# A change to a kernel

A Trainium2 kernel in raw Bass. Each change is traced through the code before it is run; then its result is given, and at the end why.

## The inputs

From the reference program:

~~~python
kernel_name = 'mk_adj_resnorm_d1_adj_512_e4be7f'
_drawn_inputs = setup_inputs
def setup_inputs(seed: int = 0):
    np.random.seed(seed)
    _w = jnp.asarray
    def _rec_inputs():
        import jax
        import jax.numpy as jnp
        _gk = jax.random.key(seed)
        x = 7.22e-05 + 1 * jax.random.normal(jax.random.fold_in(_gk, 1), (16, 1024, 512), jnp.float32)
        _a = jax.random.bernoulli(jax.random.fold_in(_gk, 2), 0.015625, (1024, 1024))
        _a = jnp.logical_or(_a, jnp.swapaxes(_a, -1, -2))
        _a = jnp.logical_or(_a, jnp.eye(1024, dtype=bool))
        _af = _a.astype(jnp.float32)
        adj = _af
        return x, adj
    x, adj = _rec_inputs()
    def _L0_gnn_setup():
        import jax, jax.numpy as jnp
        import numpy as np
        B, N, D = (8, 2048, 512)
        key = jax.random.key(seed)
        k1, k2, k3, k4, k5 = jax.random.split(key, 5)
        neuron_states = jax.random.normal(k1, (B, N, D), dtype=jnp.float32)
        adjacency = jax.random.randint(k2, (N, N), 0, 2).astype(jnp.float32)
        scale = 1.0 / np.sqrt(D)
        Wq = jax.random.normal(k3, (D, D), dtype=jnp.float32) * scale
        Wk = jax.random.normal(k4, (D, D), dtype=jnp.float32) * scale
        Wv = jax.random.normal(k5, (D, D), dtype=jnp.float32) * scale
        return {'neuron_states': neuron_states, 'adjacency': adjacency, 'Wq': Wq, 'Wk': Wk, 'Wv': Wv}
    _L0_gnn_all = _L0_gnn_setup()
    _L0_gnn_in = {k: v for k, v in _L0_gnn_all.items() if k in ('Wq', 'Wk', 'Wv', )}
    del _L0_gnn_all
    return {
        "x": x,
        "adj": adj,
        "L0_gnn_Wq": _L0_gnn_in["Wq"],
        "L0_gnn_Wk": _L0_gnn_in["Wk"],
        "L0_gnn_Wv": _L0_gnn_in["Wv"],
    }
def setup_inputs(seed=0):
    import zlib
    import numpy as np
    out = dict(_drawn_inputs(seed))
    spreads = {}
    factors = {}
    for name, (base, spread) in spreads.items():
        noise = np.random.default_rng([zlib.crc32(name.encode()), seed]).standard_normal(out[name].shape)
        drawn = base * np.exp(spread * noise) if base else spread * noise
        out[name] = jnp.asarray(drawn.astype(out[name].dtype))
    for name, factor in factors.items():
        out[name] = (out[name] * factor).astype(out[name].dtype)
    return out
~~~

## The kernel

This version passes the check below. Parts that the changes do not touch are left out, as marked.

~~~python
from contextlib import ExitStack
import concourse.bass as bass
from concourse import mybir
F32 = mybir.dt.float32
F32R = mybir.dt.float32r
ALU = mybir.AluOpType
ACT = mybir.ActivationFunctionType
AX = mybir.AxisListType
P = 128
BANK = 512
DMA = 16
EPS = 1e-5
X11, X12, X22, S1, S2, S3, S4, X21 = range(8)
B11, B21, B22, T1, T2, T3, T4 = range(7)
LEFT = {1: X11, 2: X12, 3: S4, 4: X22, 5: S1, 6: S2, 7: S3}
RIGHT = {1: B11, 2: B21, 3: B22, 4: T4, 5: T1, 6: T2, 7: T3}
# ... lines 17 to 20 left out
def adjacency_attention_layernorm(nc, x, xT, adj, wq, wk, wvT, a_kept, w_kept, out):
    B, N, D = x.shape
    KD = D // P
    MT = N // P
# ... lines 25 to 30 left out
    COPIES = (P // Q) ** 2
    SQRING = 2
    CRING = 3
    RRING = 4
    with ExitStack() as ctx:
        def sb(name, shape, dt):
            return ctx.enter_context(nc.sbuf_tensor(name, shape, dt))
        def sem(name):
            return ctx.enter_context(nc.semaphore(name))
        x_hi = sb("x_hi", [P, 8, 2, BANK], F32R)
        x_lo = sb("x_lo", [P, 8, 2, BANK], F32R)
        yv = sb("yv", [P, 14 * 2 * BANK], F32R)
        aw = sb("aw", [P, 14 * BANK], F32R)
        rel = sb("rel", [P, MT, N], F32)
        scr = sb("scr", [P, 6, N], F32)
        squares = sb("squares", [P, SQRING, BANK], F32)
        square_sum = sb("square_sum", [P, HALVES, BANK], F32)
        res = sb("res", [P, RRING, D], F32)
        block_sums = sb("block_sums", [P, N // Q], F32)
        quad_sums = sb("quad_sums", [P, MT, P // Q], F32)
        norm2 = sb("norm2", [P, MT], F32)
        rnorm = sb("rnorm", [P, MT], F32)
        minus_half = sb("minus_half", [P, MT], F32)
        stats = sb("stats", [P, 6], F32)
# ... lines 55 to 64 stand in the diff
        a_stored = sem("a_stored")
        w_stored = sem("w_stored")
        a_loaded = sem("a_loaded")
        w_loaded = sem("w_loaded")
        const_set = sem("const_set")
        w_hi_made = sem("w_hi_made")
        w_split = sem("w_split")
# ... lines 72 to 78 stand in the diff
        x_hi_made = sem("x_hi_made")
        x_split = sem("x_split")
        x_sum = sem("x_sum")
        y_done = sem("y_done")
        y_p1 = sem("y_p1")
        y_w = sem("y_w")
        y_q = sem("y_q")
        y_c11 = sem("y_c11")
        y_c12 = sem("y_c12")
        y_c22 = sem("y_c22")
        y_t1 = sem("y_t1")
        y_t2 = sem("y_t2")
        y_t4 = sem("y_t4")
        y_hi_made = [sem(f"y_hi_made{q}") for q in range(7)]
        y_split = [sem(f"y_split{q}") for q in range(7)]
        s_done = sem("s_done")
        s_p1 = sem("s_p1")
        s_u2 = sem("s_u2")
        s_r = sem("s_r")
        s_c22 = sem("s_c22")
        s_c21 = sem("s_c21")
        s_c12 = sem("s_c12")
        s_m11 = sem("s_m11")
# ... lines 102 to 107 left out
        v_hi_made = sem("v_hi_made")
# ... lines 109 to 124 left out
        v_hi = yv[:, 0:8 * BANK].rearrange("p (m e) -> p m e", m=MT)
        v_lo = yv[:, 8 * BANK:16 * BANK].rearrange("p (m e) -> p m e", m=MT)
# ... lines 127 to 135 left out
        x_raw = scr[:, 0:4, :]
# ... lines 137 to 142 left out
        def c11(i):
            return rel[:, i, 0:BANK]
        def c12(i):
            return rel[:, i, BANK:N]
        def c21(i):
            return rel[:, HT + i, 0:BANK]
        def c22(i):
            return rel[:, HT + i, BANK:N]
        y_p1_raw, y_c11_raw, y_b22_raw = [c11(0), c11(1)], [c12(0), c12(1)], [c22(0), c22(1)]
        y_b21_raw, y_t2_raw = [c11(2), c11(3)], [c21(2), c21(3)]
        y_t1_raw, y_t4_raw = [c12(2), c12(3)], [c22(2), c22(3)]
        def adj_of(m, half):
            return scr[:, adj_slot[m], half * BANK:(half + 1) * BANK]
        y_bank = {"a": (bank[0], bank[1]), "b": (bank[2], bank[3]), "c": (bank[4], bank[5])}
        y_into = {1: "a", 2: "a", 3: "a", 4: "b", 5: "b", 6: "c", 7: "c"}
        s_bank = [{"a": (bank[6], bank[7]), "c": (bank[0], bank[1]), "b": (bank[2], bank[3])},
                  {"a": (bank[4], bank[5]), "c": (bank[6], bank[7]), "b": (bank[0], bank[1])}]
        s_into = {1: "a", 2: "a", 3: "b", 5: "b", 4: "c", 6: "c", 7: "c"}
        def v_bank(m):
            return bank[(2 + m) % 8]
# ... lines 163 to 167 left out
        for pair in range(2):
            for block_name in ("m11", "m22", "m21", "m12"):
                square_order += [(block_name, 2 * pair), (block_name, 2 * pair + 1)]
        block_of = {"m11": c11, "m12": c12, "m21": c21, "m22": c22}
        masked_sem = {"m11": s_m11, "m12": s_m12, "m21": s_m21, "m22": s_m22}
# ... lines 173 to 176 left out
        SQUARES = len(square_order)
        xT_v = xT.rearrange("b (k p) n -> b p k n", p=P)
        x_v = x.rearrange("b (t p) d -> b p t d", p=P)
# ... lines 180 to 197 stand in the diff
        @block.sync
        def _(sp):
# ... lines 200 to 224 stand in the diff
            def wait_stored(b, t):
                sp.wait_ge(out_stored[t % RRING], b * (2 * DMA) + (t // RRING + 1) * DMA)
            def batch(b, last):
                sp.wait_ge(x_split, b * 8 + 8)
# ... lines 229 to 234 stand in the diff
                sp.wait_ge(s_m12, b * HT + 2)
                load_adj(7)
                if not last:
                    sp.wait_ge(s_m21, b * HT + HT)
                    sp.wait_ge(s_m22, b * HT + HT)
                    load_x(b + 1)
                    sp.wait_ge(s_m12, b * HT + HT)
                    load_adj(2)
                    load_adj(3)
                    sp.wait_ge(v_done, b * MT + MT)
                    sp.dma_start(aw[:, :].bitcast(F32), a_kept).then_inc(a_loaded, DMA)
                for t in range(MT):
                    store(b, t)
                    if t > 0:
                        wait_stored(b, t - 1)
                        if t - 1 < RRING:
                            load_res(b, t - 1 + RRING)
                        elif not last:
                            load_res(b + 1, t - 1 - RRING)
                wait_stored(b, MT - 1)
                if not last:
                    load_res(b + 1, MT - 1 - RRING)
            with sp.Fori(0, B - 1) as b:
                batch(b, False)
            batch(B - 1, True)
        @block.tensor
        def _(pe):
            def product(bank_ap, pairs, first, ready=None):
                on = not first
                for i, ((l_hi, l_lo), (r_hi, r_lo)) in enumerate(pairs):
                    if ready:
                        pe.wait_ge(*ready[i])
                    pe.matmul(bank_ap, l_hi, r_hi, start=first and i == 0, stop=False, skip_group_check=on)
                    pe.matmul(bank_ap, l_hi, r_lo, start=False, stop=False, skip_group_check=on)
                    mm = pe.matmul(bank_ap, l_lo, r_hi, start=False, stop=i == len(pairs) - 1, skip_group_check=on)
                return mm
            for k in range(KD):
# ... lines 272 to 289 stand in the diff
                        if k == 5:
                            pe.wait_ge(o_taken, b * MT + (2 + j + 1))
                        if k == 6:
                            pe.wait_ge(o_taken, b * MT + (4 + j + 1))
                        if k == 2:
                            pe.wait_ge(y_p1, b * 2 + (j + 1))
                        if k == 4:
                            pe.wait_ge(y_w, b * 2 + (j + 1))
                        if k == 7:
                            pe.wait_ge(y_q, b * 2 + (j + 1))
# ... lines 300 to 306 stand in the diff
            def s_products(b, pair):
                for k in S_ROUNDS:
                    left, right = LEFT[k], RIGHT[k]
                    if pair == 0:
                        pe.wait_ge(y_split[right], b * 2 + 2)
                    for i in (2 * pair, 2 * pair + 1):
                        j = i % 2
                        if k == 1 and pair == 0:
                            pe.wait_ge(o_taken, b * MT + (6 + j + 1))
                        if k == 1 and pair == 1:
                            pe.wait_ge(y_c22, b * 2 + (j + 1))
                        if k == 6 and pair == 0:
                            pe.wait_ge(y_c12, b * 2 + (j + 1))
                        if k == 6 and pair == 1:
                            pe.wait_ge(s_m11, b * HT + (j + 1))
                        if k == 5 and pair == 0:
                            pe.wait_ge(y_split[T3], b * 2 + (j + 1))
                        if k == 5 and pair == 1:
                            pe.wait_ge(s_c21, b * HT + (j + 1))
                        if k == 2:
                            pe.wait_ge(s_p1, b * HT + (i + 1))
                        if k == 7:
                            pe.wait_ge(s_u2, b * HT + (i + 1))
                        if k == 4:
# ... lines 331 to 337 stand in the diff
            def v_products(b):
                pe.wait_ge(w_loaded, b * DMA + DMA)
                for m in range(MT):
                    if m < 2:
                        pe.wait_ge(s_c12, b * HT + (m + 1))
                    elif m < 4:
                        pe.wait_ge(s_m11, b * HT + (m + 1))
                    elif m < 6:
                        pe.wait_ge(s_c21, b * HT + (m - 1))
# ... lines 347 to 353 stand in the diff
            def outputs(b):
                for t in range(MT):
                    c = t % CRING
                    if t < 2:
                        pe.wait_ge(v_split, b * MT + (7 + t))
                    pe.wait_ge(chunk_split, b * MT + (t + 1))
# ... lines 360 to 366 stand in the diff
                y_products(b)
                s_products(b, 0)
                s_products(b, 1)
                v_products(b)
                outputs(b)
            with pe.Fori(0, B) as b:
                batch(b)
# ... lines 374 to 382 stand in the diff
                act.activation(x_hi[:, q, :, :], raw_of[q], ACT.Copy).then_inc(x_hi_made, 1)
            for k in range(KD):
                act.wait_ge(wqk_loaded[k], 2 * DMA)
                act.activation(wq_hi[:, k, :], wq_raw[:, k, :], ACT.Copy).then_inc(w_hi_made, 1)
# ... lines 387 to 440 stand in the diff
                    act.wait_ge(blocks_turned, b * HALVES + (half_of[name] + 1))
                    target = square_sum[:, half_of[name], :]
                else:
# ... lines 444 to 447 left out
            def chunk(b, t):
                if t < CRING:
                    act.wait_ge(s_done, b * S_COUNT + S_COUNT)
                    for masked in (s_m11, s_m22, s_m21, s_m12):
                        act.wait_ge(masked, b * HT + HT)
                else:
                    act.wait_ge(o_done, b * MT + (t - CRING + 1))
# ... lines 455 to 465 stand in the diff
                s_copy(b, 2)
                s_copy(b, 3)
                for name, i in square_order[6:]:
                    square(b, name, i)
                for m in range(MT):
                    v_piece(b, m)
                    if m in (1, 2):
                        chunk(b, m - 1)
                chunk(b, 2)
                if not last:
                    act.wait_ge(v_done, b * MT + MT)
                for t in range(MT):
                    if not last:
                        for q in {0: (X22, X21), 1: (X11, X12), 2: (S1,), 3: (S3,), 4: (S2,), 5: (S4,)}.get(t, ()):
# ... lines 480 to 488 stand in the diff
                dve.wait_ge(x_hi_made, b * 8 + x_place[q])
                dve.tensor_tensor(x_lo[:, q, :, :], raw_of[q], x_hi[:, q, :, :].bitcast(F32),
                                  ALU.subtract).then_inc(x_split, 1)
            for k in range(KD):
                dve.wait_ge(w_hi_made, 2 * k + 1)
                dve.tensor_tensor(wq_lo[:, k, :], wq_raw[:, k, :], wq_hi[:, k, :].bitcast(F32),
                                  ALU.subtract).then_inc(w_split, 1)
                dve.wait_ge(w_hi_made, 2 * k + 2)
                dve.tensor_tensor(wk_lo[:, k, :], wk_raw[:, k, :], wk_hi[:, k, :].bitcast(F32),
# ... lines 498 to 582 stand in the diff
                    dve.tensor_tensor(c21(i), c21(i), adj_of(HT + i, 0), ALU.mult).then_inc(s_m21, 1)
# ... lines 584 to 596 stand in the diff
                dve.tensor_tensor(chunk_lo[t % CRING], rel[:, :, cols(t)], chunk_hi[t % CRING].bitcast(F32),
                                  ALU.subtract).then_inc(chunk_split, 1)
            def norms(b):
# ... lines 600 to 603 left out
                dve.tensor_reduce(block_sums[:, :], squares[:, :, :].rearrange("p h (c q) -> p (h c) q", q=Q),
                                  AX.X, ALU.add).then_inc(blocks_summed, 1)
                dve.wait_ge(blocks_summed, b + 1)
                for to in range(P // Q):
                    for of in range(P // Q):
                        dve.tensor_copy(quad_sums[Q * to:Q * (to + 1), :, of],
                                        block_sums[Q * of:Q * (of + 1), to::P // Q]).then_inc(quads_placed, 1)
                dve.wait_ge(quads_placed, b * COPIES + COPIES)
                dve.tensor_reduce(norm2[:, :], quad_sums[:, :, :], AX.X, ALU.add).then_inc(norm2_made, 1)
            def output(b, t):
                slot = t % RRING
# ... lines 615 to 621 stand in the diff
                dve.drain()
                dve.bn_aggr(mean_var[:, :], stats[:, :]).then_inc(mean_var_made, 1)
                dve.wait_ge(mean_var_made, b * MT + (t + 1))
                dve.tensor_scalar(var_eps[:, :], mean_var[:, 1:2], EPS, None, ALU.add).then_inc(var_made, 1)
            def normalise(b, t):
                slot = t % RRING
# ... lines 628 to 636 stand in the diff
                    if m in (1, 2):
                        chunk(b, m - 1)
                    if m == 3:
                        norms(b)
                chunk(b, 2)
                for t in range(MT):
                    if not last:
                        for q in {0: (X22, X21), 1: (X11, X12), 2: (S1,), 3: (S3,), 4: (S2,), 5: (S4,)}.get(t, ()):
                            x_piece(b + 1, q)
                    output(b, t)
# ... lines 647 to 655 stand in the diff
            pool.sem_inc(o_taken, MT)
            pool.sem_inc(square_added, SQRING)
            pool.sem_inc(blocks_turned, HALVES)
            pool.sem_inc(a_loaded, DMA)
            pool.wait_ge(const_set, 1)
            def x_sum_of(b, q):
                if q == S1:
                    pool.wait_ge(x_split, b * 8 + x_place[X21])
                    pool.tensor_tensor(raw_of[S1], raw_of[X21], raw_of[X22], ALU.add).then_inc(x_sum, 1)
                if q == S3:
                    pool.wait_ge(x_sum, b * 4 + x_sum_place[S1])
                    pool.wait_ge(x_loaded[0], b * DMA + DMA)
                    pool.tensor_tensor(raw_of[S3], raw_of[X11], raw_of[X21], ALU.subtract).then_inc(x_sum, 1)
                if q == S2:
                    pool.wait_ge(x_split, b * 8 + x_place[X11])
                    pool.wait_ge(x_sum, b * 4 + x_sum_place[S3])
                    pool.tensor_tensor(raw_of[S2], raw_of[S1], raw_of[X11], ALU.subtract).then_inc(x_sum, 1)
                if q == S4:
                    pool.wait_ge(x_split, b * 8 + x_place[X12])
                    pool.wait_ge(x_sum, b * 4 + x_sum_place[S2])
# ... lines 676 to 682 stand in the diff
                pool.tensor_tensor(y_t1_raw[j], y_b22_raw[j], y_t2_raw[j], ALU.subtract).then_inc(y_t1, 1)
            def t4_raw(b, j):
                pool.wait_ge(y_c12, b * 2 + (j + 1))
                pool.tensor_tensor(y_t4_raw[j], y_b21_raw[j], y_t2_raw[j], ALU.subtract).then_inc(y_t4, 1)
            def y_lo_piece(b, q, j, source):
                pool.wait_ge(y_hi_made[q], b * 2 + (j + 1))
                pool.tensor_tensor(y_lo[:, q, j, :], source, y_hi[:, q, j, :].bitcast(F32),
                                   ALU.subtract).then_inc(y_split[q], 1)
            def y_blocks(b):
                t1_raw(b, 0)
                t1_raw(b, 1)
                y_lo_piece(b, T1, 0, y_t1_raw[0])
                t4_raw(b, 0)
                y_lo_piece(b, T1, 1, y_t1_raw[1])
                t4_raw(b, 1)
                y_lo_piece(b, T4, 0, y_t4_raw[0])
                y_lo_piece(b, T4, 1, y_t4_raw[1])
            def mask22(b, i):
                pool.wait_ge(adj_loaded[HT + i], b * DMA + DMA)
                pool.wait_ge(s_c22, b * HT + (i + 1))
                pool.tensor_tensor(c22(i), c22(i), adj_of(HT + i, 1), ALU.mult).then_inc(s_m22, 1)
# ... lines 704 to 710 left out
            def s_blocks(b):
                for name, i in square_order:
                    if name == "m22" and i % 2 == 0:
                        mask22(b, i)
                        mask22(b, i + 1)
                    if (name, i) not in firsts:
                        add_square(b, name, i)
# ... lines 718 to 723 left out
            def batch(b, last):
                y_blocks(b)
                s_blocks(b)
                power_norm(b)
                if not last:
                    x_sum_of(b + 1, S1)
                    x_sum_of(b + 1, S3)
                power_var(b, 0)
                if not last:
                    x_sum_of(b + 1, S2)
                power_var(b, 1)
                if not last:
                    x_sum_of(b + 1, S4)
                for t in range(2, MT):
                    power_var(b, t)
# ... lines 739 to 741 left out
def kernel(x, adj, L0_gnn_Wq, L0_gnn_Wk, L0_gnn_Wv):
# ... lines 743 to 758 left out
    w_kept = nc.dram_tensor("w_kept", (P, 8 * BANK), F32).ap()
# ... lines 760 to 763 left out
~~~

## The check

Each version is built for the chip and then run in the instruction-level simulator with its race detector on. The run must end, and the outputs must be finite and agree with the reference within bounds. A version can fail by a data race, a semaphore race, a deadlock, NaN or inf, wrong values, a read of memory that it has not written, or a refusal by the build. The simulator fills memory that was never written with NaN and refuses most reads of bytes that still belong to an earlier tile.

## Change 1, to the kernel above

~~~diff
--- before.py
+++ after.py
@@ -55,10 +55,11 @@
         mean_var = sb("mean_var", [P, 2], F32)
         var_eps = sb("var_eps", [P, 1], F32)
         rstd = sb("rstd", [P, 1], F32)
-        bank = [ctx.enter_context(nc.psum_tensor(f"bank{i}", [P, BANK], F32)) for i in range(8)]
+        banks = ctx.enter_context(nc.psum_tensor("banks", [P, 8, BANK], F32))
+        bank = [banks[:, i, :] for i in range(8)]
         wqk_loaded = [sem(f"wqk_loaded{k}") for k in range(KD)]
         wv_loaded = sem("wv_loaded")
-        x_loaded = [sem(f"x_loaded{d}") for d in range(2)]
+        x_loaded = [sem(f"x_loaded{n}") for n in range(2)]
         adj_loaded = [sem(f"adj_loaded{m}") for m in range(MT)]
         res_loaded = [sem(f"res_loaded{r}") for r in range(RRING)]
         out_stored = [sem(f"out_stored{r}") for r in range(RRING)]
@@ -72,7 +73,7 @@
         wv_hi_made = sem("wv_hi_made")
         wv_split = sem("wv_split")
         a_done = sem("a_done")
-        a_copied = sem("a_copied")
+        a12_copied = sem("a12_copied")
         a_sum = sem("a_sum")
         a_hi_made = sem("a_hi_made")
         a_split = sem("a_split")
@@ -180,18 +181,25 @@
         out_v = out.rearrange("b (t p) d -> b p t d", p=P)
         adj_v = adj.rearrange("(m p) n -> p m n", p=P)
         w_stage = rel[:, :, :].rearrange("p m (a n) -> p (m a) n", n=BANK)
-        wq_raw, wk_raw, wv_raw, a_raw = (w_stage[:, KD * i:KD * (i + 1), :] for i in range(4))
-        split_stage = yv[:, 0:24 * BANK].rearrange("p (i n) -> p i n", n=BANK)
-        wq_hi, wq_lo, wk_hi, wk_lo, wv_hi0, wv_lo0 = (split_stage[:, KD * i:KD * (i + 1), :] for i in range(6))
-        wv_split_stage = yv[:, 16 * BANK:24 * BANK]
+        wq_raw, wv_raw, wk_raw, a_sums = (w_stage[:, KD * i:KD * (i + 1), :] for i in range(4))
+        def staged(first):
+            return yv[:, first * BANK:(first + KD) * BANK].rearrange("p (i n) -> p i n", n=BANK)
+        wq_hi, wv_hi0, wq_lo, wk_hi, wv_lo0, wk_lo = (staged(first) for first in (0, 4, 8, 12, 18, 22))
+        w_kept_v = w_kept.rearrange("p (k n) -> p k n", n=BANK)
         def w_v(w):
             return w.rearrange("(k p) d -> p k d", p=P)
+        A_BANK = 4
         def a_block(d, e):
-            return a_raw[:, 2 * d:2 * d + 2, e * 2 * P:(e + 1) * 2 * P]
-        a_sums = wq_raw.rearrange("p k (h e) -> p (k h) e", h=2)
+            return banks[:, A_BANK + 2 * d:A_BANK + 2 * d + 2, e * 2 * P:(e + 1) * 2 * P]
+        def a_sum_block(i):
+            return a_sums[:, i, :].rearrange("p (d e) -> p d e", d=2)
+        a12_raw = wk_raw[:, 0, :].rearrange("p (d e) -> p d e", d=2)
         a_raw_of = {B11: a_block(0, 0), B21: a_block(1, 0), B22: a_block(1, 1),
-                    T1: a_sums[:, 0:2, :], T2: a_sums[:, 2:4, :], T3: a_sums[:, 4:6, :], T4: a_sums[:, 6:8, :]}
-        A_PIECES = (B11, B21, B22, T1, T3, T2, T4)
+                    T1: a_sum_block(0), T2: a_sum_block(1), T3: a_sum_block(2), T4: a_sum_block(3)}
+        A_PIECES = (B11, T1, B21, T2, T4, T3, B22)
+        A_SUMS = (T1, T3, T2, T4)
+        a_place = {q: i + 1 for i, q in enumerate(A_PIECES)}
+        a_sum_place = {q: i + 1 for i, q in enumerate(A_SUMS)}
         def cols(i):
             return slice(i * P, (i + 1) * P)
         block = ctx.enter_context(nc.Block())
@@ -200,25 +208,26 @@
             def load_adj(m):
                 sp.dma_start(scr[:, adj_slot[m], :], adj_v[:, m, :]).then_inc(adj_loaded[m], DMA)
             def load_x(b):
-                for d in (1, 0):
-                    sp.dma_start(x_raw[:, 2 * d:2 * d + 2, :], xT_v[b, :, 2 * d:2 * d + 2, :]).then_inc(x_loaded[d], DMA)
+                for n in (1, 0):
+                    rows = slice(n * BANK, (n + 1) * BANK)
+                    sp.dma_start(x_raw[:, :, rows], xT_v[b, :, :, rows]).then_inc(x_loaded[n], DMA)
             def load_res(b, t):
                 sp.dma_start(res[:, t % RRING, :], x_v[b, :, t, :]).then_inc(res_loaded[t % RRING], DMA)
             for k in range(KD):
                 sp.dma_start(wq_raw[:, k, :], w_v(wq)[:, k, :]).then_inc(wqk_loaded[k], DMA)
                 sp.dma_start(wk_raw[:, k, :], w_v(wk)[:, k, :]).then_inc(wqk_loaded[k], DMA)
             load_x(0)
-            sp.dma_start(wv_raw, w_v(wvT)).then_inc(wv_loaded, DMA)
+            for h in range(2):
+                sp.dma_start(wv_raw[:, 2 * h:2 * h + 2, :], w_v(wvT)[:, 2 * h:2 * h + 2, :]).then_inc(wv_loaded, DMA)
             load_adj(2)
             load_adj(3)
             for t in range(RRING):
                 load_res(0, t)
-            sp.wait_ge(wv_split, KD)
-            sp.dma_start(w_kept, wv_split_stage.bitcast(F32)).then_inc(w_stored, DMA)
+            sp.wait_ge(wv_split, 2)
+            sp.dma_start(w_kept_v[:, 0:KD, :], wv_hi0.bitcast(F32)).then_inc(w_stored, DMA)
+            sp.dma_start(w_kept_v[:, KD:2 * KD, :], wv_lo0.bitcast(F32)).then_inc(w_stored, DMA)
             sp.wait_ge(a_split, 7)
             sp.dma_start(a_kept, aw[:, :].bitcast(F32)).then_inc(a_stored, DMA)
-            sp.wait_ge(w_stored, DMA)
-            sp.wait_ge(a_stored, DMA)
             def store(b, t):
                 sp.wait_ge(normed, b * MT + (t + 1))
                 sp.dma_start(out_v[b, :, t, :], res[:, t % RRING, :]).then_inc(out_stored[t % RRING], DMA)
@@ -229,6 +238,8 @@
                 for m in (0, 1, 4, 5):
                     load_adj(m)
                 sp.wait_ge(y_done, b * Y_COUNT + Y_COUNT)
+                sp.wait_ge(w_stored, 2 * DMA)
+                sp.wait_ge(a_stored, DMA)
                 sp.dma_start(aw[:, 0:8 * BANK].bitcast(F32), w_kept).then_inc(w_loaded, DMA)
                 sp.wait_ge(s_m12, b * HT + 1)
                 load_adj(6)
@@ -272,18 +283,20 @@
                 pe.wait_ge(w_split, 2 * k + 2)
                 for j in range(KD):
                     l_hi, l_lo = wq_hi[:, k, cols(j)], wq_lo[:, k, cols(j)]
-                    pe.matmul(bank[j][:], l_hi, wk_hi[:, k, :], start=(k == 0), stop=False)
-                    pe.matmul(bank[j][:], l_hi, wk_lo[:, k, :], start=False, stop=False)
-                    mm = pe.matmul(bank[j][:], l_lo, wk_hi[:, k, :], start=False, stop=(k == KD - 1))
+                    into = bank[A_BANK + j]
+                    pe.matmul(into, l_hi, wk_hi[:, k, :], start=(k == 0), stop=False)
+                    pe.matmul(into, l_hi, wk_lo[:, k, :], start=False, stop=False)
+                    mm = pe.matmul(into, l_lo, wk_hi[:, k, :], start=False, stop=(k == KD - 1))
                     if k == KD - 1:
                         mm.then_inc(a_done, 1)
-            pe.wait_ge(a_split, 7)
-            pe.wait_ge(wv_split, KD)
             def y_products(b):
                 pe.wait_ge(a_loaded, b * DMA + DMA)
                 for k in Y_ROUNDS:
                     left, right = LEFT[k], RIGHT[k]
                     pe.wait_ge(x_split, b * 8 + x_place[left])
+                    pe.wait_ge(a_split, a_place[right])
+                    if k == 6:
+                        pe.wait_ge(a_sum, a_sum_place[T3])
                     for j in range(2):
                         if k == 1:
                             pe.wait_ge(o_taken, b * MT + (0 + j + 1))
@@ -300,7 +313,7 @@
                         if k == 3:
                             pe.wait_ge(y_c11, b * 2 + (j + 1))
                             pe.wait_ge(y_split[B11], b * 2 + (j + 1))
-                        product(y_bank[y_into[k]][j][:],
+                        product(y_bank[y_into[k]][j],
                                 [((a_hi[:, right, d, cols(j)], a_lo[:, right, d, cols(j)]),
                                   (x_hi[:, left, d, :], x_lo[:, left, d, :])) for d in range(2)],
                                 k in (1, 5, 6, 3)).then_inc(y_done, 1)
@@ -331,7 +344,7 @@
                             pe.wait_ge(s_r, b * HT + (i + 1))
                         if k == 3:
                             pe.wait_ge(s_c22, b * HT + (i + 1))
-                        product(s_bank[pair][s_into[k]][j][:],
+                        product(s_bank[pair][s_into[k]][j],
                                 [((x_hi[:, left, d, cols(i)], x_lo[:, left, d, cols(i)]),
                                   (y_hi[:, right, d, :], y_lo[:, right, d, :])) for d in range(2)],
                                 k in (1, 6, 5)).then_inc(s_done, 1)
@@ -347,7 +360,7 @@
                     else:
                         pe.wait_ge(s_c12, b * HT + (m - 3))
                     blocks = (X11, X12) if m < HT else (X21, X22)
-                    product(v_bank(m)[:],
+                    product(v_bank(m),
                             [((x_hi[:, blocks[k // 2], k % 2, cols(m % HT)], x_lo[:, blocks[k // 2], k % 2, cols(m % HT)]),
                               (wv_hi[:, k, :], wv_lo[:, k, :])) for k in range(KD)],
                             True).then_inc(v_done, 1)
@@ -360,7 +373,7 @@
                     ready = None
                     if t == 0:
                         ready = [(v_split, b * MT + (m + 1)) for m in range(MT)]
-                    product(bank[t][:],
+                    product(bank[t],
                             [((chunk_hi[c][:, m, :], chunk_lo[c][:, m, :]), (v_hi[:, m, :], v_lo[:, m, :]))
                              for m in range(MT)], True, ready).then_inc(o_done, 1)
             def batch(b):
@@ -374,9 +387,9 @@
         @block.scalar
         def _(act):
             def x_piece(b, q):
-                if q in (X22, X12):
+                if q in (X22, X21):
                     act.wait_ge(x_loaded[1], b * DMA + DMA)
-                elif q in (X21, X11):
+                elif q in (X11, X12):
                     act.wait_ge(x_loaded[0], b * DMA + DMA)
                 else:
                     act.wait_ge(x_sum, b * 4 + x_sum_place[q])
@@ -387,54 +400,59 @@
                 act.activation(wk_hi[:, k, :], wk_raw[:, k, :], ACT.Copy).then_inc(w_hi_made, 1)
             for q in (X22, X21, X11, X12):
                 x_piece(0, q)
-            for j in range(KD):
-                act.wait_ge(a_done, j + 1)
-                act.activation(a_raw[:, j, :], bank[j][:], ACT.Copy).then_inc(a_copied, 1)
-            for i, q in enumerate(A_PIECES):
-                if q in (T1, T2, T3, T4):
-                    act.wait_ge(a_sum, {T1: 1, T3: 2, T2: 3, T4: 4}[q])
+            def wv_hi_piece(h):
+                act.wait_ge(wv_loaded, 2 * DMA)
+                act.activation(wv_hi0[:, 2 * h:2 * h + 2, :], wv_raw[:, 2 * h:2 * h + 2, :], ACT.Copy).then_inc(wv_hi_made, 1)
+            def a_hi_piece(q):
+                if q in A_SUMS:
+                    act.wait_ge(a_sum, a_sum_place[q])
                 else:
-                    act.wait_ge(a_copied, KD)
+                    act.wait_ge(a_done, 2 if q == B11 else KD)
                 act.activation(a_hi[:, q, :, :], a_raw_of[q], ACT.Copy).then_inc(a_hi_made, 1)
-            for q in (S1, S3):
-                x_piece(0, q)
-            act.wait_ge(wv_loaded, DMA)
-            for k in range(KD):
-                act.activation(wv_hi0[:, k, :], wv_raw[:, k, :], ACT.Copy).then_inc(wv_hi_made, 1)
-            for q in (S2, S4):
-                x_piece(0, q)
-            act.wait_ge(w_stored, DMA)
+            x_piece(0, S1)
+            wv_hi_piece(0)
+            wv_hi_piece(1)
+            act.wait_ge(a_done, 2)
+            act.activation(a12_raw, a_block(0, 1), ACT.Copy).then_inc(a12_copied, 1)
+            for q in (B11, T1, B21):
+                a_hi_piece(q)
+            x_piece(0, S3)
+            a_hi_piece(T2)
             def y_hi_piece(b, q, j, source):
                 act.activation(y_hi[:, q, j, :], source, ACT.Copy).then_inc(y_hi_made[q], 1)
-            def y_blocks(b):
+            def y_first(b):
                 for j in range(2):
                     act.wait_ge(y_done, y_count(b, 1, j))
-                    act.activation(y_p1_raw[j], y_bank["a"][j][:], ACT.Copy).then_inc(y_p1, 1)
+                    act.activation(y_p1_raw[j], y_bank["a"][j], ACT.Copy).then_inc(y_p1, 1)
+            def y_blocks(b, first):
                 for j in range(2):
                     act.wait_ge(y_done, y_count(b, 2, j))
-                    act.activation(y_c11_raw[j], y_bank["a"][j][:], ACT.Copy).then_inc(y_c11, 1)
-                    y_hi_piece(b, B11, j, y_bank["a"][j][:])
+                    act.activation(y_c11_raw[j], y_bank["a"][j], ACT.Copy).then_inc(y_c11, 1)
+                    y_hi_piece(b, B11, j, y_bank["a"][j])
                 for j in range(2):
                     act.wait_ge(y_done, y_count(b, 4, j))
-                    y_hi_piece(b, T3, j, y_bank["b"][j][:])
+                    y_hi_piece(b, T3, j, y_bank["b"][j])
                 for j in range(2):
                     act.wait_ge(y_t2, b * 2 + (j + 1))
                     y_hi_piece(b, T2, j, y_t2_raw[j])
+                if first:
+                    act.wait_ge(w_stored, 2 * DMA)
                 for j in range(2):
                     act.wait_ge(y_c22, b * 2 + (j + 1))
                     y_hi_piece(b, B22, j, y_b22_raw[j])
                 for j in range(2):
-                    act.wait_ge(y_t1, b * 2 + (j + 1))
-                    y_hi_piece(b, T1, j, y_t1_raw[j])
                     act.wait_ge(y_c12, b * 2 + (j + 1))
                     y_hi_piece(b, B21, j, y_b21_raw[j])
+            def y_t1_block(b, j):
+                act.wait_ge(y_t1, b * 2 + (j + 1))
+                y_hi_piece(b, T1, j, y_t1_raw[j])
             def y_last_block(b):
                 for j in range(2):
                     act.wait_ge(y_t4, b * 2 + (j + 1))
                     y_hi_piece(b, T4, j, y_t4_raw[j])
             def s_copy(b, i):
                 act.wait_ge(s_done, s_count(b, 1, i))
-                act.activation(c21(i), s_bank[i // 2]["a"][i % 2][:], ACT.Copy).then_inc(s_p1, 1)
+                act.activation(c21(i), s_bank[i // 2]["a"][i % 2], ACT.Copy).then_inc(s_p1, 1)
             def square(b, name, i):
                 act.wait_ge(masked_sem[name], b * HT + (i + 1))
                 if (name, i) in firsts:
@@ -455,11 +473,15 @@
                 act.activation(chunk_hi[t % CRING], rel[:, :, cols(t)], ACT.Copy).then_inc(chunk_hi_made, 1)
             def v_piece(b, m):
                 act.wait_ge(v_done, b * MT + (m + 1))
-                act.activation(v_hi[:, m, :], v_bank(m)[:], ACT.Copy).then_inc(v_hi_made, 1)
-            def batch(b, last):
-                y_blocks(b)
+                act.activation(v_hi[:, m, :], v_bank(m), ACT.Copy).then_inc(v_hi_made, 1)
+            def batch(b, first, last):
+                if not first:
+                    y_first(b)
+                y_blocks(b, first)
                 s_copy(b, 0)
+                y_t1_block(b, 0)
                 s_copy(b, 1)
+                y_t1_block(b, 1)
                 y_last_block(b)
                 for name, i in square_order[0:6]:
                     square(b, name, i)
@@ -480,9 +502,15 @@
                             x_piece(b + 1, q)
                     if t + CRING < MT:
                         chunk(b, t + CRING)
-            with act.Fori(0, B - 1) as b:
-                batch(b, False)
-            batch(B - 1, True)
+            y_first(0)
+            x_piece(0, S2)
+            for q in (T4, T3, B22):
+                a_hi_piece(q)
+            x_piece(0, S4)
+            batch(0, True, False)
+            with act.Fori(1, B - 1) as b:
+                batch(b, False, False)
+            batch(B - 1, False, True)
         @block.vector
         def _(dve):
             def x_piece(b, q):
@@ -498,85 +526,98 @@
                                   ALU.subtract).then_inc(w_split, 1)
             for q in (X22, X21, X11, X12):
                 x_piece(0, q)
-            dve.wait_ge(a_copied, KD)
-            dve.tensor_tensor(a_raw_of[T1], a_block(0, 1), a_block(0, 0), ALU.subtract).then_inc(a_sum, 1)
-            dve.tensor_tensor(a_raw_of[T3], a_block(1, 1), a_block(0, 1), ALU.subtract).then_inc(a_sum, 1)
-            dve.wait_ge(a_sum, 1)
-            dve.tensor_tensor(a_raw_of[T2], a_block(1, 1), a_raw_of[T1], ALU.subtract).then_inc(a_sum, 1)
-            dve.wait_ge(a_sum, 3)
-            dve.tensor_tensor(a_raw_of[T4], a_raw_of[T2], a_block(1, 0), ALU.subtract).then_inc(a_sum, 1)
-            for i, q in enumerate(A_PIECES):
-                dve.wait_ge(a_hi_made, i + 1)
+            def a_sum_of(q):
+                if q == T1:
+                    dve.wait_ge(a12_copied, 1)
+                    dve.tensor_tensor(a_raw_of[T1], a12_raw, a_block(0, 0), ALU.subtract).then_inc(a_sum, 1)
+                if q == T3:
+                    dve.wait_ge(a_done, KD)
+                    dve.tensor_tensor(a_raw_of[T3], a_block(1, 1), a12_raw, ALU.subtract).then_inc(a_sum, 1)
+                if q == T2:
+                    dve.wait_ge(a_sum, a_sum_place[T1])
+                    dve.tensor_tensor(a_raw_of[T2], a_block(1, 1), a_raw_of[T1], ALU.subtract).then_inc(a_sum, 1)
                 if q == T4:
-                    dve.wait_ge(a_sum, 4)
+                    dve.wait_ge(a_sum, a_sum_place[T2])
+                    dve.tensor_tensor(a_raw_of[T4], a_raw_of[T2], a_block(1, 0), ALU.subtract).then_inc(a_sum, 1)
+            def a_lo_piece(q):
+                dve.wait_ge(a_hi_made, a_place[q])
                 dve.tensor_tensor(a_lo[:, q, :, :], a_raw_of[q], a_hi[:, q, :, :].bitcast(F32),
                                   ALU.subtract).then_inc(a_split, 1)
-            for q in (S1, S3):
-                x_piece(0, q)
-            for k in range(KD):
-                dve.wait_ge(wv_hi_made, k + 1)
-                dve.tensor_tensor(wv_lo0[:, k, :], wv_raw[:, k, :], wv_hi0[:, k, :].bitcast(F32),
-                                  ALU.subtract).then_inc(wv_split, 1)
-            for q in (S2, S4):
-                x_piece(0, q)
-            dve.wait_ge(w_stored, DMA)
+            x_piece(0, S1)
+            a_sum_of(T1)
+            a_lo_piece(B11)
+            a_sum_of(T3)
+            a_lo_piece(T1)
+            a_sum_of(T2)
+            a_lo_piece(B21)
+            a_sum_of(T4)
+            a_lo_piece(T2)
+            x_piece(0, S3)
+            x_piece(0, S2)
             def y_lo_piece(b, q, j, source):
                 dve.wait_ge(y_hi_made[q], b * 2 + (j + 1))
                 dve.tensor_tensor(y_lo[:, q, j, :], source, y_hi[:, q, j, :].bitcast(F32),
                                   ALU.subtract).then_inc(y_split[q], 1)
-            def y_blocks(b):
-                a, bb, c = y_bank["a"], y_bank["b"], y_bank["c"]
+            def y_first(b):
+                bb = y_bank["b"]
                 for j in range(2):
                     dve.wait_ge(y_p1, b * 2 + (j + 1))
                     dve.wait_ge(y_done, y_count(b, 5, j))
-                    dve.tensor_tensor(y_b22_raw[j], bb[j][:], y_p1_raw[j], ALU.add).then_inc(y_w, 1)
-                for j in range(2):
-                    y_lo_piece(b, B11, j, a[j][:])
+                    dve.tensor_tensor(y_b22_raw[j], bb[j], y_p1_raw[j], ALU.add).then_inc(y_w, 1)
+            def y_blocks(b, first):
+                a, bb, c = y_bank["a"], y_bank["b"], y_bank["c"]
+                for j in range(2):
+                    y_lo_piece(b, B11, j, a[j])
+                if first:
+                    dve.wait_ge(wv_split, 2)
                 for j in range(2):
                     dve.wait_ge(y_w, b * 2 + (j + 1))
                     dve.wait_ge(y_done, y_count(b, 6, j))
-                    dve.tensor_tensor(y_b21_raw[j], c[j][:], y_b22_raw[j], ALU.add).then_inc(y_q, 1)
+                    dve.tensor_tensor(y_b21_raw[j], c[j], y_b22_raw[j], ALU.add).then_inc(y_q, 1)
                 for j in range(2):
                     dve.wait_ge(y_c11, b * 2 + (j + 1))
                     dve.wait_ge(y_hi_made[T3], b * 2 + (j + 1))
-                    dve.tensor_tensor(y_t2_raw[j], bb[j][:], y_c11_raw[j], ALU.add).then_inc(y_t2, 1)
-                    y_lo_piece(b, T3, j, bb[j][:])
+                    dve.tensor_tensor(y_t2_raw[j], bb[j], y_c11_raw[j], ALU.add).then_inc(y_t2, 1)
+                    y_lo_piece(b, T3, j, bb[j])
                 for j in range(2):
                     y_lo_piece(b, T2, j, y_t2_raw[j])
                 for j in range(2):
                     dve.wait_ge(y_done, y_count(b, 7, j))
-                    dve.tensor_tensor(y_b22_raw[j], c[j][:], y_b22_raw[j], ALU.add).then_inc(y_c22, 1)
-                for j in range(2):
-                    y_lo_piece(b, B22, j, y_b22_raw[j])
+                    dve.tensor_tensor(y_b22_raw[j], c[j], y_b22_raw[j], ALU.add).then_inc(y_c22, 1)
                 for j in range(2):
                     dve.wait_ge(y_q, b * 2 + (j + 1))
                     dve.wait_ge(y_done, y_count(b, 3, j))
-                    dve.tensor_tensor(y_b21_raw[j], a[j][:], y_b21_raw[j], ALU.add).then_inc(y_c12, 1)
+                    dve.tensor_tensor(y_b21_raw[j], a[j], y_b21_raw[j], ALU.add).then_inc(y_c12, 1)
                 for j in range(2):
                     y_lo_piece(b, B21, j, y_b21_raw[j])
-            def s_blocks(b, pair):
+            def s_blocks(b, pair, first=False):
                 a, bb, c = (s_bank[pair][n] for n in ("a", "b", "c"))
                 tiles = (2 * pair, 2 * pair + 1)
                 for i in tiles:
                     dve.wait_ge(s_p1, b * HT + (i + 1))
                     dve.wait_ge(s_done, s_count(b, 6, i))
-                    dve.tensor_tensor(c12(i), c[i % 2][:], c21(i), ALU.add).then_inc(s_u2, 1)
+                    dve.tensor_tensor(c12(i), c[i % 2], c21(i), ALU.add).then_inc(s_u2, 1)
+                if pair == 0:
+                    if first:
+                        dve.wait_ge(w_stored, 2 * DMA)
+                    for j in range(2):
+                        y_lo_piece(b, B22, j, y_b22_raw[j])
                 for i in tiles:
                     dve.wait_ge(adj_loaded[i], b * DMA + DMA)
                     dve.wait_ge(s_done, s_count(b, 2, i))
-                    dve.tensor_tensor(c11(i), a[i % 2][:], adj_of(i, 0), ALU.mult).then_inc(s_m11, 1)
+                    dve.tensor_tensor(c11(i), a[i % 2], adj_of(i, 0), ALU.mult).then_inc(s_m11, 1)
                 for i in tiles:
                     if pair == 0:
                         dve.wait_ge(y_t1, b * 2 + (i + 1))
                     dve.wait_ge(s_done, s_count(b, 7, i))
-                    dve.tensor_tensor(c22(i), c[i % 2][:], c21(i), ALU.add).then_inc(s_r, 1)
+                    dve.tensor_tensor(c22(i), c[i % 2], c21(i), ALU.add).then_inc(s_r, 1)
                 for i in tiles:
                     dve.wait_ge(s_r, b * HT + (i + 1))
                     dve.wait_ge(s_done, s_count(b, 5, i))
-                    dve.tensor_tensor(c22(i), bb[i % 2][:], c22(i), ALU.add).then_inc(s_c22, 1)
+                    dve.tensor_tensor(c22(i), bb[i % 2], c22(i), ALU.add).then_inc(s_c22, 1)
                 for i in tiles:
                     dve.wait_ge(s_done, s_count(b, 4, i))
-                    dve.tensor_tensor(c21(i), c[i % 2][:], c21(i), ALU.add).then_inc(s_c21, 1)
+                    dve.tensor_tensor(c21(i), c[i % 2], c21(i), ALU.add).then_inc(s_c21, 1)
                 for i in tiles:
                     dve.wait_ge(adj_loaded[HT + i], b * DMA + DMA)
                     dve.wait_ge(s_c21, b * HT + (i + 1))
@@ -584,13 +625,13 @@
                 for i in tiles:
                     dve.wait_ge(s_u2, b * HT + (i + 1))
                     dve.wait_ge(s_done, s_count(b, 3, i))
-                    dve.tensor_tensor(c12(i), bb[i % 2][:], c12(i), ALU.add).then_inc(s_c12, 1)
+                    dve.tensor_tensor(c12(i), bb[i % 2], c12(i), ALU.add).then_inc(s_c12, 1)
                 for i in tiles:
                     dve.wait_ge(s_c12, b * HT + (i + 1))
                     dve.tensor_tensor(c12(i), c12(i), adj_of(i, 1), ALU.mult).then_inc(s_m12, 1)
             def v_piece(b, m):
                 dve.wait_ge(v_hi_made, b * MT + (m + 1))
-                dve.tensor_tensor(v_lo[:, m, :], v_bank(m)[:], v_hi[:, m, :].bitcast(F32),
+                dve.tensor_tensor(v_lo[:, m, :], v_bank(m), v_hi[:, m, :].bitcast(F32),
                                   ALU.subtract).then_inc(v_split, 1)
             def chunk(b, t):
                 dve.wait_ge(chunk_hi_made, b * MT + (t + 1))
@@ -615,7 +656,7 @@
                 dve.wait_ge(res_loaded[slot], b * (2 * DMA) + (t // RRING + 1) * DMA)
                 dve.wait_ge(rnorm_made, b + 1)
                 dve.wait_ge(o_done, b * MT + (t + 1))
-                dve.scalar_tensor_tensor(out=res[:, slot, :], in0=bank[t][:], scalar=rnorm[:, t:t + 1],
+                dve.scalar_tensor_tensor(out=res[:, slot, :], in0=bank[t], scalar=rnorm[:, t:t + 1],
                                          in1=res[:, slot, :], op0=ALU.mult, op1=ALU.add).then_inc(o_taken, 1)
                 dve.wait_ge(o_taken, b * MT + (t + 1 + MT))
                 dve.bn_stats(stats[:, :], res[:, slot, :])
@@ -628,9 +669,11 @@
                 dve.wait_ge(rstd_made, b * MT + (t + 1))
                 dve.tensor_scalar(res[:, slot, :], res[:, slot, :], mean_var[:, 0:1], rstd[:, 0:1],
                                   ALU.subtract, ALU.mult).then_inc(normed, 1)
-            def batch(b, last):
-                y_blocks(b)
-                s_blocks(b, 0)
+            def batch(b, first, last):
+                if not first:
+                    y_first(b)
+                y_blocks(b, first)
+                s_blocks(b, 0, first)
                 s_blocks(b, 1)
                 for m in range(MT):
                     v_piece(b, m)
@@ -647,9 +690,14 @@
                     if t + CRING < MT:
                         chunk(b, t + CRING)
                     normalise(b, t)
-            with dve.Fori(0, B - 1) as b:
-                batch(b, False)
-            batch(B - 1, True)
+            y_first(0)
+            for q in (T4, T3, B22):
+                a_lo_piece(q)
+            x_piece(0, S4)
+            batch(0, True, False)
+            with dve.Fori(1, B - 1) as b:
+                batch(b, False, False)
+            batch(B - 1, False, True)
         @block.gpsimd
         def _(pool):
             pool.memset(minus_half[:, :], -0.5).then_inc(const_set, 1)
@@ -676,7 +724,11 @@
                     pool.tensor_tensor(raw_of[S4], raw_of[X12], raw_of[S2], ALU.subtract).then_inc(x_sum, 1)
             for q in X_SUMS:
                 x_sum_of(0, q)
-            pool.wait_ge(w_stored, DMA)
+            for h in range(2):
+                pool.wait_ge(wv_hi_made, h + 1)
+                pool.tensor_tensor(wv_lo0[:, 2 * h:2 * h + 2, :], wv_raw[:, 2 * h:2 * h + 2, :],
+                                   wv_hi0[:, 2 * h:2 * h + 2, :].bitcast(F32), ALU.subtract).then_inc(wv_split, 1)
+            pool.wait_ge(w_stored, 2 * DMA)
             def t1_raw(b, j):
                 pool.wait_ge(y_t2, b * 2 + (j + 1))
                 pool.wait_ge(y_c22, b * 2 + (j + 1))
~~~

### Trace

1. Hunks in order.
- PSUM: eight `bank{i}` tensors become one `banks` [P,8,512]; `a_copied` becomes `a12_copied`.
- Staging: `rel` (16 pieces of 512) and `yv` (28 pieces) are re-laid out. A stays in banks 4 to 7. `A_PIECES` is reordered.
- SP: x is loaded by n halves, wv in two DMAs, w_kept in two DMAs; the stored waits move into the batch.
- PE: A goes into banks 4 to 7; two upfront waits become `a_split` per right operand plus `a_sum` at k=6.
- ACT, DVE: the prologue interleaves with batch 0 through `y_first`; batch 0 is peeled; T1 hi and B22 lo move later.
- Pool: computes wv_lo and waits `w_stored` 32.

2. Space and shapes. `banks` is 8*512*4 = 16384 B per partition, all of PSUM, as before. `a_block(d,e)` is [P,2,256] at banks 4+2d and 5+2d, matching `a_hi[:, q, :, :]`. Each matmul writes one 512-column bank.

3. Is any DVE instruction given two PSUM inputs? The Trainium skill's PSUM page says that the second would be read as zeros. T1 takes `a12_raw` (SBUF) and `a_block(0, 0)`; T3 takes `a_block(1, 1)` and `a12_raw`; T2 and T4 take one block and one SBUF sum; the lo pieces take one block or one SBUF sum, and a_hi. At most one PSUM input each.

4. `rel` pieces: wq_raw 0-3, wv_raw 4-7, wk_raw 8-11, a_sums 12-15. c11(i)=2i, c12(i)=2i+1, c21(i)=8+2i, c22(i)=9+2i. So y_p1_raw is 0,2; y_c11_raw 1,3; y_b22_raw 9,11; y_b21_raw 4,6; y_t1_raw 5,7; y_t2_raw 12,14; y_t4_raw 13,15; a12_raw 8.
- Piece 8: ACT writes it after `a_done` 2. PE had waited `w_split` 8, so wk_lo has read it.
- Pieces 0,2 and 1,3: ACT writes after `y_done`, behind the same `w_split` waits.
- Pieces 9,11: DVE itself waited `w_hi_made` up to 8, so ACT's reads are over.
- Pieces 4,6: `dve.wait_ge(wv_split, 2)` comes first, and wv_split follows wv_hi_made.
- Pieces 12,14 (raw T1, T3): DVE writes y_t2 after its lo pieces, which waited `a_hi_made` up to 7.
- Pieces 13,15 (raw T2, T4): Pool writes after `y_c12`, which DVE signals after the same pieces.
- Piece 8 again: s_copy(0) needs s_done, behind all of y_products and `a_split` 7.

5. `yv`: wq_hi 0-3, wv_hi0 4-7, wq_lo 8-11, wk_hi 12-15, wv_lo0 18-21, wk_lo 22-25. The definitions of y_hi and y_lo are left out. Seven pairs each in a 28-piece buffer suggest B22 and T1 at hi 4-7 and lo 18-21. The printed guards fit that: ACT waits `w_stored` 32 before B22 hi, DVE before B22 lo, and Pool before T1 lo. Other y pieces land on q/k staging that PE read before the awaited `y_done`, or on pieces 16, 17, 26 and 27, which hold no staging.

6. Is w_kept in the right order? Pieces 0-3 get wv_hi0 and 4-7 get wv_lo0, as the old contiguous 16-23 did. The reload waits `w_stored` 32 and `a_stored` 16. Two DMAs of 16 make 32 only when both are complete, so no partial count meets the wait; `wv_loaded` at 32 is likewise full.

7. x loading. v_products picks X11, X12 for m<4, so the first index is the n half. `x_loaded[1]` now covers X21 and X22, which ACT's changed test states. Pool S1 reads both after `x_split` X21; S3 waits `x_loaded[0]` for X11 and x_sum for S1; S2 and S4 wait the splits of X11 and X12. `raw_of` is left out. Both DMAs still follow the old waits on s_m21 and s_m22 and cover the same scr slots.

8. Place counts. ACT's hi order is B11,T1,B21,T2,T4,T3,B22, and DVE's lo order is the same, matching places 1 to 7. Sums run T1,T3,T2,T4 on DVE, places 1 to 4. x pieces run X22,X21,X11,X12,S1,S3,S2,S4 on both engines, unchanged.

9. Can batch 0 deadlock? k=1 needs X11 and a_split 1: both are produced before y_first. k=5 needs S1 and a_split 2. DVE's S2 lo waits ACT's S2 hi, which waits Pool's `x_sum` and, through `y_first(0)`, y_done of k=1. k=6 needs S2, a_split 4 and a_sum 2, all before DVE's y_first. k=4 needs T4 (5) and y_w; k=7 T3 (6); k=3 S4 and B22 (7). These come after y_first, which asks only k=1 and k=5. Y_ROUNDS is left out, but `y_first` and A_PIECES agree with 1,5,2,6,4,7,3. SP's a_split 7 wait needs nothing SP still has to issue, and `a_loaded` is preset to 16.

10. Moved y pieces. B22 lo now follows u2, which needs s_done of k=1 and k=6; k=3 reads B22, and DVE takes k=3 last. S_ROUNDS is left out; the DVE order suggests B22 is needed at the end. B22 lo still precedes the write of c22(0), c22(1), and `y_t1` covers Pool's read. T1 hi follows s_copy(0) and s_copy(1), which need only k=1. T1 hi reads 5,7; the first overwrite, c12(2), follows PE's k=5 of pair 0, which waits `y_split[T1]`.

11. Are banks 4 to 7 free before reuse? y k=6 starts banks 4,5. Their readers are the a12 copy, B11 hi, T1 sum and B11 lo; `a_split` 4 and `a_sum` 2 cover all. s k=1 starts banks 6,7 behind `a_split` 7, which covers B21, B22, T3, T2 and T4. PE's A writes: ACT reads banks 4,5 after a_done 2 while PE finishes 6,7, which are different banks.

12. Do ACT and DVE touch one bank together? After `a12_copied`, ACT runs B11 hi on `a_block(0, 0)` and DVE may run the T1 sum on the same block; neither waits for the other. Likewise B21 hi beside the T3 or T2 sum in banks 6,7. The skill's PSUM page says that a ScalarE read with a VectorE read of one bank and quadrant raises a collision on silicon and may return wrong data. As memory races, both sides are reads with no write between, so the values do not depend on order. Elsewhere the kernel has ACT and DVE take one bank in turn, so this is a new kind of overlap. It is the one open exposure.

13. Loops. Fori(1, B-1) with batch 0 and batch 15 outside gives 16 batches. At b=1, `y_first(b)` then `y_blocks` restores the old order, apart from the moved T1 hi and B22 lo. PE's constant waits on `a_split` and `a_sum` stay met.

14. Weighing. Every write checked has a line that orders it, and no cycle appears. The riskiest new access is PE's k=6 start in banks 4,5 over A, closed by `pe.wait_ge(a_sum, a_sum_place[T3])` with `a_split` 4. The unordered paired reads of step 12 would count as a bank conflict if the check treats two reads so; as a race over data they are harmless. The forecast is a pass, with B as the main alternative.

Verdict before the run: it passes the check (chance of passing: 64 in 100).

### Result

The version failed with a data race.

~~~text
PsumBankConflict: PSUM bank conflict (core 0): DVE READ(banks) and the earlier Activation READ(banks) both use PSUM bank 4, partitions 0-31, and nothing orders them: the earlier instruction is Activation instruction #17 and engine DVE is only synchronized with Activation instructions through #16.
Prior Instruction I-1031 : ACT Activation wait:S[a_done]>=2 out=[dt.float32r@aw_set:[[7168, 128], [1, 512]]] in=[dt.float32@banks_set+2048:[[4096, 128], [512, 2], [1, 256]], 0, 1, 0] func=ActivationFunctionType.Copy  update:S[a_hi_made]++1
Current Instruction I-1615 : DVE TensorTensor wait:S[a12_copied]>=1 out=[dt.float32@rel_set+6144:[[8192, 128], [1, 512]]] in=[dt.float32@rel_set+4096:[[8192, 128], [1, 512]], dt.float32@banks_set+2048:[[4096, 128], [512, 2], [1, 256]]] op=AluOpType.subtract  update:S[a_sum]++1
~~~

## Trying a fix

Step 12 found this: `I-1031` is ACT's B11 `a_hi` copy (#17), `I-1615` DVE's T1 sum, covered only through #16, the `a12_raw` copy. Each bank pair needs ACT's read finished first, so DVE also waits for `a_hi_made` at B11, and at B21 before T3, for banks 6 and 7.

~~~diff
--- before.py
+++ after.py
@@ -530,7 +530,9 @@
                 if q == T1:
                     dve.wait_ge(a12_copied, 1)
+                    dve.wait_ge(a_hi_made, a_place[B11])
                     dve.tensor_tensor(a_raw_of[T1], a12_raw, a_block(0, 0), ALU.subtract).then_inc(a_sum, 1)
                 if q == T3:
                     dve.wait_ge(a_done, KD)
+                    dve.wait_ge(a_hi_made, a_place[B21])
                     dve.tensor_tensor(a_raw_of[T3], a_block(1, 1), a12_raw, ALU.subtract).then_inc(a_sum, 1)
                 if q == T2:
~~~

The counts are 1 and 3. ACT reaches B21 after T1 hi, which needs only `a_sum` 1, already made before DVE's T3 wait, so no cycle forms. T2, B21 lo and T4 follow T3 on DVE; ACT's B22 hi follows `a_sum` 4 and B22 lo follows `a_hi_made` 7. What remains is a second fault hidden behind this one, chiefly in the left-out maps of `y_hi`, `y_lo` and `raw_of`. Chance of passing: 85 in 100.

The patched version failed with a data race.

~~~text
RaceCondition: Single-core race (core 0)
WRITE(rel) without proper synchronization with prior op READ(rel) which is DVE instruction #27, but this WRITE is only synchronized with DVE instructions through #26.
Prior Instruction I-1645 : DVE TensorTensor wait:S[a_hi_made]>=6 out=[dt.float32r@aw_set+6144:[[7168, 128], [1, 512]]] in=[dt.float32@rel_set+7168:[[8192, 128], [1, 512]], dt.float32@aw_set+2560:[[7168, 128], [1, 512]]] op=AluOpType.subtract  update:S[a_split]++1
Current Instruction I-1668 : DVE TensorTensor wait:S[y_hi_made5]>=2 out=[dt.float32@rel_set+7168:[[8192, 128], [1, 512]]] in=[dt.float32@banks_set+1536:[[4096, 128], [1, 512]], dt.float32@rel_set+1536:[[8192, 128], [1, 512]]] op=AluOpType.add  update:S[y_t2]++1
~~~

### A second try, on top of the first

The first fault is gone; one that it hid shows. DVE #27, `I-1645`, is the T3 lo piece: it reads `a_sums` piece 14 (7168 / 512) and raises `a_split` to 6. `I-1668` writes `y_t2_raw[1]`, `c21(3)`, also piece 14. Program order on DVE is not counted, and PE's k=4 waits only `a_split` 5, hence #26. Peeling this piece into batch 0 set it off, and step 4 trusted program order. DVE must wait for its own increments: `a_split` 7 before these writes covers every lo piece. The same slip stands in `s_blocks`: B22 lo, moved behind `s_u2`, reads `y_b22_raw`, and `s_r` overwrites it as `c22(0)` and `c22(1)`. PE's k=7 waits `s_u2` and `y_split[T3]`, not `y_split[B22]`, so that wait is added too.

~~~diff
--- before.py
+++ after.py
@@ -573,4 +573,5 @@
                 if first:
                     dve.wait_ge(wv_split, 2)
+                    dve.wait_ge(a_split, 7)
                 for j in range(2):
                     dve.wait_ge(y_w, b * 2 + (j + 1))
@@ -612,4 +613,5 @@
                     if pair == 0:
                         dve.wait_ge(y_t1, b * 2 + (i + 1))
+                        dve.wait_ge(y_split[B22], b * 2 + (i + 1))
                     dve.wait_ge(s_done, s_count(b, 7, i))
                     dve.tensor_tensor(c22(i), c[i % 2], c21(i), ALU.add).then_inc(s_r, 1)
~~~

Both waits count DVE's own earlier increments: seven lo pieces precede `batch(0, True, False)`, and B22 lo precedes `s_r` in every batch with two increments, so neither can deadlock. They order both overwrites. Pieces 4 to 7 are covered by `wv_split` 2 and `w_stored`, pieces 13 and 15 through `y_c12`. The remaining risk is another overwrite behind one engine's own read, at a line left out, which is why the odds stay short of certain. Chance of passing: 82 in 100.

The patched version passed the check.

The pass bears out the four waits together: no run tested the `y_split[B22]` wait alone, and the patched version was not run on a chip. The patch cures the printed faults. It gives up the overlap of ACT's B11 and B21 hi copies with DVE's sums. `a_split` 7 is one more than T3 lo needs. "Peeling this piece into batch 0" is inexact: it stands before `batch(0, True, False)`, and the removed `pe.wait_ge(a_split, 7)` mattered.

## Why change 1 failed

The rule that decides the first fault comes from its message and from the Trainium skill's PSUM page: no two engines on one bank and quadrant at once, reads against reads included. The passing kernel copied A to SBUF and waited `a_copied` at `KD`, so DVE's sums read no PSUM.

The rule of the second fault comes from its message: an overwrite by a DVE instruction needs a wait or an explicit drain that covers the earlier read, even when both are on one engine. Before the change, PE's upfront `pe.wait_ge(a_split, 7)` stood ahead of all `y_products`, so any wait on `y_done` covered every lo piece of A. The B22 lo pieces ran ahead of the B21 lo pieces, so DVE's wait for k=2's `s_done`, behind PE's wait on `y_split[B21]`, covered them before `s_r`.

Results on a chip can be wrong for the first fault: the page reports `PSUM_COLLISION` on every execute with overlapping ScalarE and VectorE reads, with mostly wrong data. This kernel on silicon: not run. For the second fault only the check's message is shown; nothing printed shows a wrong value from it on a chip.

The trace in hindsight. Step 12 found the exact pair and quoted the page, then argued that "both sides are reads with no write between, so the values do not depend on order". The page it cited says colliding readers mostly get wrong data, so that sentence contradicts its own source. Step 14 then called the pair harmless "as a race over data", although it had itself named a bank conflict as the way the check might count it. The page's rule and the single wait on `a12_copied` were enough to decide.

The overlap of B21 hi with the T3 and T2 sums, also in step 12, is real from the code, but no run showed it. The patched version orders it.

Step 1's "A stays in banks 4 to 7" holds only for the new version: before the change A was accumulated in banks 0 to 3 and copied out.

Step 4 let "DVE writes y_t2 after its lo pieces" stand as the guard of pieces 12 and 14. The second run refused that for piece 14. Step 10's "B22 lo still precedes the write of c22(0), c22(1)" rests on the same program order. No message shows that pair, and the patched version adds a wait for it. Step 14's "Every write checked has a line that orders it" is false for the same reason: no wait covered the T3 lo read before the write of piece 14.

To carry over. When a change drops a PSUM-to-SBUF copy and lets ScalarE and VectorE read the banks directly, pair every access to each bank and quadrant across the engines and require that the waits order them, even when both only read. When it also moves a read later or removes an upfront wait, find the wait or explicit drain that covers that read before each overwrite, on the same engine too.
